# A change to a kernel

A Trainium2 kernel in raw Bass for eight cores. Each change is traced through the code before it is run; then its result is given, and at the end why.

## The inputs

From the reference program:

~~~python
kernel_name = 'mk_seq_postln_d1_jaxref_1024_2afbf0'
def setup_inputs(seed: int = 0):
    np.random.seed(seed)
    _w = jnp.asarray
    def _L0_attn_setup():
        import jax, jax.numpy as jnp
        import numpy as np
        EPS = 1e-06
        N_HEADS = 16
        def elu_feature_map(x):
            return jax.nn.elu(x) + 1.0
        key = jax.random.key(seed)
        ks = jax.random.split(key, 5)
        B, S, D = (4, 4096, 1024)
        scale = 1.0 / np.sqrt(D)
        x = jax.random.normal(ks[0], (B, S, D), dtype=jnp.float32)
        Wq = jax.random.normal(ks[1], (D, D), dtype=jnp.float32) * scale
        Wk = jax.random.normal(ks[2], (D, D), dtype=jnp.float32) * scale
        Wv = jax.random.normal(ks[3], (D, D), dtype=jnp.float32) * scale
        Wo = jax.random.normal(ks[4], (D, D), dtype=jnp.float32) * scale
        return {'x': x, 'Wq': Wq, 'Wk': Wk, 'Wv': Wv, 'Wo': Wo}
    _L0_attn_in = _L0_attn_setup()
    def _L0_ffn_setup():
        import jax, jax.numpy as jnp
        import numpy as np
        DIM = 1024
        HIDDEN = 3072
        SCALE = 1.0 / 127.0
        def _dequant(w_int, dtype):
            return w_int.astype(dtype) * jnp.asarray(SCALE, dtype)
        key = jax.random.key(seed)
        k_x, k_g, k_u, k_d = jax.random.split(key, 4)
        x = jax.random.normal(k_x, (4, 2048, DIM), dtype=jnp.float32)
        w_gate = jax.random.randint(k_g, (HIDDEN, DIM), -127, 128, dtype=jnp.int32)
        w_up = jax.random.randint(k_u, (HIDDEN, DIM), -127, 128, dtype=jnp.int32)
        w_down = jax.random.randint(k_d, (DIM, HIDDEN), -127, 128, dtype=jnp.int32)
        return {'x': x, 'w_gate': w_gate, 'w_up': w_up, 'w_down': w_down}
    _L0_ffn_in = _L0_ffn_setup()
    _d = {
        "L0_attn_x": _L0_attn_in["x"],
        "L0_attn_Wq": _L0_attn_in["Wq"],
        "L0_attn_Wk": _L0_attn_in["Wk"],
        "L0_attn_Wv": _L0_attn_in["Wv"],
        "L0_attn_Wo": _L0_attn_in["Wo"],
        "L0_ffn_w_gate": _L0_ffn_in["w_gate"],
        "L0_ffn_w_up": _L0_ffn_in["w_up"],
        "L0_ffn_w_down": _L0_ffn_in["w_down"],
    }
    _x0 = _d["L0_attn_x"]
    _d["L0_attn_x"] = jax.random.normal(jax.random.fold_in(jax.random.key(seed), 1), (16, 2048, 1024), dtype=_x0.dtype)
    del _x0
    return _d
~~~

## The kernel

This version passes the check below. Parts that the changes do not touch are left out, as marked.

~~~python
import contextlib
import numpy as np
import concourse.bass as bass
import concourse.mybir as mybir
from concourse.bass_utils import run_bass_kernel_spmd
F32 = mybir.dt.float32
BF16 = mybir.dt.bfloat16
I32 = mybir.dt.int32
AF = mybir.ActivationFunctionType
ALU = mybir.AluOpType
NCORES = 8
SEQ = 2048
NSEQ = 2
D = 1024
NJ = 8
# ... lines 16 to 18 left out
NM = 24
TOKENS = NSEQ * SEQ
TILE = 512
NT = TOKENS // TILE
TPS = SEQ // TILE
CPT = TILE // 128
NCH = SEQ // 128
NP = NJ // 2
INV127 = 1.0 / 127.0
EPS_ATTN = 1e-6
EPS_LN = 1e-5
SB0 = 2176
NLN = 6
NSTG = 3
# ... lines 33 to 38 stand in the diff
        o += [("K", t, c) for c in range(CPT)]
    for t in (0, 1):
        o += [("V", t, c) for c in range(CPT)]
    for t in (0, 1):
        o += [("Q", t, p) for p in range(NP)]
    for t in range(2, NT):
# ... lines 45 to 70 stand in the diff
    return o
def bank_places():
    place, used, last = {}, [0] * 4, -1
    wide = False
    for n, g in enumerate(tensor_order()):
        if g == ("A", 1, 0):
# ... lines 77 to 84 left out
def ln_places():
    place, slot = {}, {}
    free = list(range(NLN))
    for g in tensor_order():
        if g[0] in "OD":
            place[g] = len(place)
            if g[0] == "O":
                slot[g[1:]] = free.pop(0)
            else:
                free.append(slot[g[1:]])
    return place, slot
def build_program():
    nc = bass.Bass("TRN2", target_bir_lowering=False,
                   detect_race_conditions=False, dynamic_dma_scratch_size=2048)
    x_hbm = nc.dram_tensor("x", [TOKENS, D], F32, kind="ExternalInput")
    xt_hbm = nc.dram_tensor("xt", [NT, 128, NJ * TILE], F32, kind="ExternalInput")
    w_imgs = {n: nc.dram_tensor(n, [128, NJ * D], F32, kind="ExternalInput")
              for n in ("wq", "wk", "wv", "wo")}
    wi_imgs = {n: nc.dram_tensor(n, [NM, 128, D], I32, kind="ExternalInput")
               for n in ("wgi", "wui", "wdi")}
    out_hbm = nc.dram_tensor("out", [TOKENS, D], F32, kind="ExternalOutput")
    scr_gu = nc.dram_tensor("scr_gu", [NM, 128, 2 * D], BF16)
    scr_q = nc.dram_tensor("scr_q", [TPS, 128, NJ * TILE], BF16)
    place = bank_places()
    kq_no = kq_places()
    ln_no, ln_slot = ln_places()
    with contextlib.ExitStack() as ctx:
        E = ctx.enter_context
        def at(name, kb, shape, dtype):
# ... lines 114 to 119 stand in the diff
        wk = at("wk_sb", 64, [128, NJ, D], BF16)
        wv = at("wv_sb", 80, [128, NJ, D], BF16)
        wq = at("wq_sb", 96, [128, NJ, D], BF16)
        wd = at("wd_sb", 64, [128, NM, D], BF16)
        wo = at("wo_sb", 112, [128, NJ, D], BF16)
        wgu = at("wgu", 112, [128, 4, 2 * D], BF16)
        xT = at("xT", 128, [128, 3, NJ, TILE], BF16)
        h_fm = at("h_fm", 128, [128, NM, TILE], BF16)
        xt_stage = at("xt_stage", 152, [128, 2, D], F32)
        x_f32 = at("x_f32", 152, [128, 2, D], F32)
        v_tm = at("v_tm", 160, [128, 4, D], BF16)
        ln1T = at("ln1T", 160, [128, NJ, TILE], BF16)
        q_stage = at("q_stage", 168, [128, NP, 2, TILE], BF16)
        outb = at("outb", 168, [128, 2, D], F32)
        wst = at("wst", 176, [128, NSTG, D], F32)
        wbf = at("wbf", 188, [128, NSTG, D], BF16)
        texp = at("texp", 194, [128, 3, D], BF16)
        z_f32 = at("z_f32", 200, [128, D], F32)
        zbd = at("zbd", 204, [128, NSEQ, NJ, 128], BF16)
        kvt_bd = at("kvt_bd", 208, [128, NJ, 128], BF16)
        ksum = at("ksum", 210, [128, D], F32)
        ksum_bf = at("ksum_bf", 214, [128, D], BF16)
        silu_b = at("silu_b", 218, [128, 2, TILE], BF16)
        stats = at("stats", 220, [128, 4, 16], F32)
        consts = at("consts", 220.5, [128, 4], F32)
        ones = at("ones", 220.625, [128, HD], BF16)
        ln1_bf = [at(f"ln1_bf{i}", kb, [128, D], BF16)
                  for i, kb in enumerate((210, 212, 214, 216, 188, 190))]
        a_mat = (a_mat0, a_mat1)
        wst_i = wst[:].bitcast(I32)
        ps = [E(nc.psum_tensor(f"ps{i}", [128, D], F32)) for i in range(4)]
        def S(name):
            return E(nc.semaphore(name))
        pair_done = [S(f"pair_done{i}") for i in range(4)]
        pair_free = [S(f"pair_free{i}") for i in range(4)]
        pe_kv = S("pe_kv")
        dve_const, dve_xt, dve_w, dve_min = S("dve_const"), S("dve_xt"), S("dve_w"), S("dve_min")
        dve_kvt, dve_zbd, dve_rz = S("dve_kvt"), S("dve_zbd"), S("dve_rz")
        dve_bn, dve_var, dve_ln = S("dve_bn"), S("dve_var"), S("dve_ln")
# ... lines 159 to 164 stand in the diff
        d_wbf = [S(f"d_wbf{i}") for i in range(NSTG)]
        d_qst = [S(f"d_qst{i}") for i in range(NP)]
        d_ql = S("d_ql")
        d_x = [S(f"d_x{i}") for i in range(2)]
        d_lt = [S(f"d_lt{i}") for i in range(2)]
        d_out = [S(f"d_out{i}") for i in range(2)]
        d_gu = [S(f"d_gu{i}") for i in range(4)]
        def done(kind, t, i):
            p, n = place[kind, t, i]
            return pair_done[p], n + 1
        def freed(kind, t, i):
            p, n = place[kind, t, i]
            return pair_free[p], n + 1
# ... lines 178 to 196 stand in the diff
            def job(n):
                r = n % NSTG
# ... lines 199 to 204 stand in the diff
                    else:
                        if n < JOB_WD:
                            m, gi = divmod(n - JOB_GU, 2)
                            src = wi_imgs[("wgi", "wui")[gi]][m]
                        else:
                            src = wi_imgs["wdi"][n - JOB_WD]
                        e.dma_start(wst_i[:, r, :], src).then_inc(d_wst[r], 16)
                k = n - NSTG - JOB_GU
                if 0 <= k < 2 * NM:
                    m, gi = divmod(k, 2)
                    e.wait_ge(pool_w, JOB_GU + k + 1)
                    e.dma_start(scr_gu[m, :, gi * D:(gi + 1) * D], wbf[:, k % NSTG, :]
                                ).then_inc(d_wbf[k % NSTG], 16)
            def store_q(t, p):
                e.wait_ge(*freed("Q", t, p))
                e.dma_start(scr_q[t - TPS, :, p * D:(p + 1) * D],
                            q_stage[:, p, :, :].rearrange("p a b -> p (a b)")
                            ).then_inc(d_qst[p], 16)
            def load_q(t):
                e.wait_ge(*done("O", t - TPS, 3))
                for p in range(NP):
                    e.wait_ge(d_qst[p], 16 * (t - TPS + 1))
                e.dma_start(q_fm[:, t - TPS, :, :].rearrange("p a b -> p (a b)"),
                            scr_q[t - TPS]).then_inc(d_ql, 16)
            def load_x(t, c):
                n = 2 * t + c // 2
                if n:
                    pt, pc = (t, c - 2) if c >= 2 else (t - 1, c + 2)
                    e.wait_ge(dve_ln, ln_no["O", pt, pc] + 1)
                else:
                    e.wait_ge(dve_xt, 4 * NT)
                tok0 = t * TILE + c * 128
                e.dma_start(x_f32[:, c % 2, :], x_hbm[tok0:tok0 + 128, :]).then_inc(d_x[c % 2], 16)
            def transpose_ln1(t, c):
                n = 2 * t + c // 2
                e.wait_ge(dve_ln, ln_no["O", t, c] + 1)
                if t:
                    e.wait_ge(*done("G", t - 1, NM - 1))
# ... lines 243 to 248 left out
            def load_slab(t, m):
                if t == 0:
                    for k in (2 * m, 2 * m + 1):
                        e.wait_ge(d_wbf[k % NSTG], 16 * (k // NSTG + 1))
                if t or m >= 4:
                    e.wait_ge(*(done("G", t, m - 4) if m >= 4 else done("G", t - 1, NM - 4 + m)))
                else:
                    e.wait_ge(*done("A", 1, NJ - 1))
                e.dma_start(wgu[:, m % 4, :], scr_gu[m]).then_inc(d_gu[m % 4], 16)
            def store_out(t, c):
                e.wait_ge(dve_ln, ln_no["D", t, c] + 1)
                tok0 = t * TILE + c * 128
                e.dma_start(out_hbm[tok0:tok0 + 128, :], outb[:, c % 2, :]).then_inc(d_out[c % 2], 16)
            for s in range(4):
                load_xt(0, s)
                load_w(2 * s)
                load_w(2 * s + 1)
            for s in range(4):
# ... lines 267 to 321 stand in the diff
                for m in range(NM):
                    if m + 4 < NM:
                        load_slab(t, m + 4)
                    if t == 0 and n < JOB_WD + NM:
                        job(n)
                        n += 1
                    if t and m == 0:
                        store_out(t - 1, 2)
                    if t and m == 2:
                        store_out(t - 1, 3)
                    if t + 1 < NT and m in (3, 4):
                        load_x(t + 1, m - 3)
                    if m == 10 and TPS <= t + 2 < NT:
                        load_q(t + 2)
# ... lines 336 to 344 stand in the diff
                    transpose_ln1(t + 1, 2)
                    transpose_ln1(t + 1, 3)
                else:
                    for c in range(CPT):
                        store_out(t, c)
            e.wait_ge(d_out[0], 16 * 2 * NT)
            e.wait_ge(d_out[1], 16 * 2 * NT)
        def tensor_program(e):
            def claim(kind, t, i):
                p, n = place[kind, t, i]
                if n:
                    e.wait_ge(pair_free[p], n)
                if p == 3 and (kind, t, i) != ("K", 0, 3):
                    e.wait_ge(dve_kvt, 4)
                return ps[p], pair_done[p]
# ... lines 360 to 365 stand in the diff
                                      w[:, j, hl * 512:(hl + 1) * 512],
# ... lines 367 to 388 stand in the diff
                mm.then_inc(sem, 1)
            def kv(t, c):
                n = CPT * t + c
                e.wait_ge(*freed("K", t, c))
                e.wait_ge(*freed("V", t, c))
                if n == 0:
                    e.wait_ge(*freed("K", 0, 3))
                elif n == NCH:
                    e.wait_ge(dve_kvt, 2)
                for i in range(NJ):
                    mm = e.matmul(kv_ps[:, i * 128:(i + 1) * 128],
                                  v_tm[:, n % 4, i * 128:(i + 1) * 128],
                                  k_tm[:, n % 8, i * 128:(i + 1) * 128],
                                  start=(n % NCH == 0 and i % 4 == 0), stop=(n % NCH == NCH - 1),
                                  skip_group_check=True)
                mm.then_inc(pe_kv, 1)
            def s_group(s):
                out, sem = claim("S", s, 0)
                e.wait_ge(pool_ksb, s + 1)
                e.wait_ge(dve_const, 1)
                for i in range(NJ):
                    mm = e.matmul(out[:, i * HD:(i + 1) * HD], ksum_bf[:, i * 128:(i + 1) * 128],
                                  ones[:], start=True, stop=True)
                mm.then_inc(sem, 1)
            def a_group(s, i):
                out, sem = claim("A", s, i)
                e.wait_ge(dve_kvt, 2 * (s + 1))
                e.wait_ge(pool_w, NJ)
                for hl in range(2):
                    mm = e.matmul(out[:, hl * 512:(hl + 1) * 512], kvt_bd[:, i, :],
                                  wo[:, i, hl * 512:(hl + 1) * 512], start=True, stop=True)
                mm.then_inc(sem, 1)
            def z_group(t, p):
                s = t // TPS
                out, sem = claim("Z", t, p)
                if t < TPS:
                    e.wait_ge(*freed("Q", t, p))
                else:
                    e.wait_ge(d_ql, 16 * (t - TPS + 1))
                e.wait_ge(dve_zbd, 2 * (s + 1))
                for hl in range(2):
                    i = 2 * p + hl
                    mm = e.matmul(out[:, hl * 512:(hl + 1) * 512], zbd[:, s, i, :],
                                  q_fm[:, t % TPS, i, :], start=True, stop=True)
                mm.then_inc(sem, 1)
            def o_group(t, c):
                s = t // TPS
                out, sem = claim("O", t, c)
                e.wait_ge(pool_q, NP * (t + 1))
                e.wait_ge(*freed("A", s, NJ - 1))
                e.wait_ge(*freed("A", s, NJ - 2))
                for i in range(NJ):
                    for hl in range(2):
                        mm = e.matmul(out[:, hl * 512:(hl + 1) * 512],
                                      q_fm[:, t % TPS, i, c * 128:(c + 1) * 128],
                                      a_mat[s][:, i, hl * 512:(hl + 1) * 512],
                                      start=(i == 0), stop=(i == NJ - 1))
                mm.then_inc(sem, 1)
            def gu_group(t, m):
                out, sem = claim("G", t, m)
# ... lines 449 to 453 left out
                    for j in range(NJ):
                        mm = e.matmul(out[:, gi * 512:(gi + 1) * 512],
                                      wgu[:, m % 4, gi * D + j * 128:gi * D + (j + 1) * 128],
                                      ln1T[:, j, :], start=(j == 0), stop=(j == NJ - 1))
# ... lines 458 to 468 stand in the diff
                                      wd[:, m, hl * 512:(hl + 1) * 512],
                                      start=(m == 0), stop=(m == NM - 1))
# ... lines 471 to 480 stand in the diff
                                      xT[:, 0, j, c * 128:(c + 1) * 128],
                                      wk[:, j, hl * 512:(hl + 1) * 512],
                                      start=(j == 0), stop=(j == NJ - 1))
                    if j == NJ - 1:
                        mm.then_inc(pair_done[c], 1)
            for c in range(CPT):
                k_group(1, c)
            for c in range(CPT):
                v_group(0, c)
                if c:
                    kv(0, c - 1)
            for c in range(CPT):
                v_group(1, c)
                if c:
                    kv(1, c - 1)
                else:
                    kv(0, 3)
            for p in range(NP):
                q_group(0, p)
                if p == 0:
                    kv(1, 3)
            for p in range(NP):
                q_group(1, p)
# ... lines 504 to 547 stand in the diff
                    gu_group(t, m)
# ... lines 549 to 556 stand in the diff
                    o_group(t + 1, 3)
                    d_group(t, 2)
                    d_group(t, 3)
                else:
                    for c in range(CPT):
# ... lines 562 to 573 stand in the diff
                              w_stage[:, n % 8, :]).then_inc(dve_w, 1)
            def elu_fin(kind, t, i, out):
                n = kq_no[kind, t, i]
                p, u = place[kind, t, i]
# ... lines 578 to 582 left out
            def k_fin(t, c):
                n = CPT * t + c
# ... lines 585 to 587 left out
                elu_fin("K", t, c, k_tm[:, n % 8, :])
            def q_fin(t, p):
                if t < TPS:
                    out = q_fm[:, t, 2 * p:2 * p + 2, :]
                else:
                    out = q_stage[:, p, :, :]
                    if t > TPS:
                        e.wait_ge(d_qst[p], 16 * (t - TPS))
                elu_fin("Q", t, p, out.rearrange("p a b -> p (a b)"))
            def kvt_fin(s):
                e.wait_ge(pe_kv, NCH * (s + 1))
                if s:
                    e.wait_ge(*done("A", 0, NJ - 1))
# ... lines 601 to 605 left out
            def zbd_fin(s):
                p, u = place["S", s, 0]
                e.wait_ge(pair_done[p], u + 1)
                for b in range(2):
                    hs = slice(64 * b, 64 * b + 64)
                    cp = e.tensor_copy(zbd[hs, s, :, hs],
                                       ps[p][hs, 0:512].rearrange("p (i d) -> p i d", i=NJ))
                    cp.then_inc(dve_zbd, 1)
                e.wait_ge(dve_zbd, 2 * (s + 1))
                e.nop().then_inc(pair_free[p], 1)
            def recip(t, p, k):
                if k == 0:
                    e.wait_ge(*freed("Z", t, p))
# ... lines 619 to 631 left out
            def out_fin(t, c):
                p, u = place["O", t, c]
                x = x_f32[:, c % 2, :]
                e.wait_ge(d_x[c % 2], 16 * (2 * t + c // 2 + 1))
                e.wait_ge(pair_done[p], u + 1)
                e.scalar_tensor_tensor(x, ps[p][:], 1.0, x, ALU.mult, ALU.add
                                       ).then_inc(pair_free[p], 1)
                e.wait_ge(pair_free[p], u + 1)
                if t == 0 and c == 2:
                    e.wait_ge(*done("S", 1, 0))
                elif t == 0 and c == 0:
                    e.wait_ge(pool_ksb, 2)
                layer_norm(ln_no["O", t, c], x, ln1_bf[ln_slot[t, c]][:])
            def down_fin(t, c):
# ... lines 646 to 650 left out
                else:
                    for r in range(NP):
                        e.wait_ge(d_qst[r], 16 * TPS)
# ... lines 654 to 658 left out
            def h_fin(t, m):
                p, u = place["G", t, m]
                e.wait_ge(act_silu, NM * t + m + 1)
# ... lines 662 to 670 left out
            for s in range(4):
                cast_xt(0, s)
                cast_w(2 * s)
            for c in range(CPT):
                k_fin(0, c)
                cast_xt(1, c)
            for c in range(CPT):
                k_fin(1, c)
                cast_w(8 + 2 * c)
            for n in range(16, 24, 2):
                cast_w(n)
            for s in range(4):
# ... lines 683 to 718 stand in the diff
                    h_fin(t, m)
                    if t + 1 < NT:
                        for m0, p in Z_AT.items():
# ... lines 722 to 729 stand in the diff
                    out_fin(t + 1, 3)
                    down_fin(t, 2)
                    down_fin(t, 3)
                else:
                    for c in range(CPT):
                        down_fin(t, c)
        def scalar_program(e):
            def cast_w(n):
                e.wait_ge(d_w[n % 8], 16 * (n // 8 + 1))
                e.activation((wk, wv, wq)[n // 8][:, n % 8, :], w_stage[:, n % 8, :],
                             AF.Copy).then_inc(act_w, 1)
            def expo(kind, t, i):
                n = kq_no[kind, t, i]
                p, u = place[kind, t, i]
                e.wait_ge(pair_done[p], u + 1)
                if n >= 3:
                    before = [g for g, k in kq_no.items() if k == n - 3][0]
                    e.wait_ge(*freed(*before))
                e.activation(texp[:, n % 3, :], ps[p][:], AF.Exp).then_inc(act_exp, 1)
            def v_fin(t, c):
                n = CPT * t + c
                p, u = place["V", t, c]
# ... lines 752 to 755 left out
            def a_fin(s, i):
                p, u = place["A", s, i]
                e.wait_ge(pair_done[p], u + 1)
# ... lines 759 to 764 stand in the diff
                e.wait_ge(pair_done[p], u + 1)
                n = NP * t + i
                if n:
# ... lines 768 to 770 left out
            def silu(t, m):
                n = NM * t + m
                p, u = place["G", t, m]
                e.wait_ge(pair_done[p], u + 1)
                if n >= 2:
                    e.wait_ge(*(freed("G", t, m - 2) if m >= 2 else freed("G", t - 1, NM - 2 + m)))
# ... lines 777 to 780 left out
            for c in range(CPT):
                expo("K", 0, c)
            for c in range(CPT):
                expo("K", 1, c)
                cast_w(9 + 2 * c)
            for c in range(CPT):
                v_fin(0, c)
                cast_w(17 + 2 * c)
            for c in range(CPT):
                v_fin(1, c)
            for t in (0, 1):
                for p in range(NP):
                    expo("Q", t, p)
            for t in range(2, NT):
                if t == TPS:
                    e.wait_ge(dve_const, 1)
# ... lines 797 to 818 stand in the diff
            for t in range(NT):
                for m in range(NM):
                    silu(t, m)
                    if t + 1 < NT and m in Z_AT:
                        z_fin(t + 1, Z_AT[m])
        def gpsimd_program(e):
            def add_k(t, c):
                n = CPT * t + c
                e.wait_ge(*freed("K", t, c))
# ... lines 828 to 835 left out
            def ksum_fin(s):
                e.wait_ge(pool_ks, NCH * (s + 1))
                if s:
                    e.wait_ge(*done("S", 0, 0))
# ... lines 840 to 846 stand in the diff
                    k = n - JOB_GU
                    if k >= NSTG:
                        e.wait_ge(d_wbf[k % NSTG], 16 * (k // NSTG))
                    e.tensor_copy(wbf[:, k % NSTG, :], wst_i[:, r, :]).then_inc(pool_w, 1)
                else:
                    m = n - JOB_WD
                    if m == 0:
                        e.wait_ge(*done("K", NT - 1, 3))
                    elif m == 8:
                        e.wait_ge(*done("V", NT - 1, 3))
                    elif m == 16:
                        e.wait_ge(*done("Q", NT - 1, 3))
                    e.tensor_copy(wd[:, m, :], wst_i[:, r, :]).then_inc(pool_w, 1)
            def scale_q(t, p):
                n = NP * t + p
                e.wait_ge(dve_rz, 4 * (n + 1))
                qp = q_fm[:, t % TPS, 2 * p:2 * p + 2, :].rearrange("p a b -> p (a b)")
                e.tensor_tensor(qp, qp, z_f32[:], ALU.mult).then_inc(pool_q, 1)
            def rstd(kind, t, c):
                n = ln_no[kind, t, c]
                st = stats[:, n % 4, :]
                e.wait_ge(dve_var, n + 1)
                e.tensor_tensor(st[:, 15:16], st[:, 14:15], consts[:, 1:2], ALU.pow
                                ).then_inc(pool_rstd, 1)
# ... lines 871 to 901 stand in the diff
                if t + 1 < NT:
                    for p in range(NP):
                        if t == 0:
                            for k in range(5):
                                if n < JOB_WD + NM:
# ... lines 907 to 914 stand in the diff
                    rstd("O", t + 1, 3)
                    rstd("D", t, 2)
                    rstd("D", t, 3)
                else:
                    for c in range(CPT):
                        rstd("D", t, c)
# ... lines 921 to 930 left out
def kernel(L0_attn_x, L0_attn_Wq, L0_attn_Wk, L0_attn_Wv, L0_attn_Wo,
# ... lines 932 to 940 left out
    imgs = {
# ... lines 942 to 945 left out
        "wgi": np.ascontiguousarray(
            wg.T.reshape(NJ, 128, NM, 128).transpose(2, 1, 0, 3).reshape(NM, 128, D)),
        "wui": np.ascontiguousarray(
            wu.T.reshape(NJ, 128, NM, 128).transpose(2, 1, 0, 3).reshape(NM, 128, D)),
        "wdi": np.ascontiguousarray(wd.T.reshape(NM, 128, D)),
# ... lines 951 to 953 left out
    for c in range(NCORES):
        xc = X[NSEQ * c:NSEQ * (c + 1)].reshape(TOKENS, D)
        im = {"x": np.ascontiguousarray(xc),
              "xt": np.ascontiguousarray(
                  xc.reshape(NT, TILE, NJ, 128).transpose(0, 3, 2, 1)
                  .reshape(NT, 128, NJ * TILE))}
# ... lines 960 to 967 left out
~~~

## The check

Each version is built for the chip and then run in the instruction-level simulator with its race detector on. The run must end, and the outputs must be finite and agree with the reference within bounds. A version can fail by a data race, a semaphore race, a deadlock, NaN or inf, wrong values, a read of memory that it has not written, or a refusal by the build. The simulator fills memory that was never written with NaN and refuses most reads of bytes that still belong to an earlier tile.

## Change 1, to the kernel above

~~~diff
--- before.py
+++ after.py
@@ -33,6 +33,8 @@
 Z_AT = {1: 0, 6: 1, 11: 2, 16: 3}
 JOB_GU = NJ
 JOB_WD = NJ + 2 * NM
+def jobs_in(t):
+    return {2: 9, 3: 9, 4: 10, 5: 6, 6: 6, 7: 7}[t]
 def tensor_order():
     o = []
     for t in (0, 1):
@@ -45,26 +47,30 @@
         for c in range(CPT):
             o.append(("K", t, c))
             if t == TPS:
-                if c == 0:
-                    o.append(("S", 0, 0))
-                o += [("A", 0, 2 * c), ("A", 0, 2 * c + 1)]
+                o.append(("A", 0, c))
         for c in range(CPT):
             o.append(("V", t, c))
             if t >= TPS and c == 0:
                 o.append(("Z", 0, t - TPS))
-        if t < NT - 2:
-            o += [("Q", t, p) for p in range(NP)]
-    o += [("Q", 6, 0), ("Q", 6, 1), ("A", 1, 0), ("A", 1, 1), ("O", 0, 0), ("A", 1, 2),
-          ("A", 1, 3), ("Q", 6, 2), ("A", 1, 4), ("A", 1, 5), ("O", 0, 1), ("A", 1, 6),
-          ("A", 1, 7), ("Q", 6, 3), ("S", 1, 0), ("O", 0, 2), ("Q", 7, 0), ("O", 0, 3),
-          ("Q", 7, 1), ("Q", 7, 2), ("Q", 7, 3)]
+        if t <= TPS:
+            for p in range(NP):
+                o.append(("Q", t, p))
+                if t == TPS - 1 and p == 2:
+                    o.append(("S", 0, 0))
+                if t == TPS:
+                    o.append(("A", 0, 4 + p))
+    o += [("Q", 5, 0), ("Q", 5, 1), ("A", 1, 0), ("Q", 5, 2), ("A", 1, 1), ("Q", 5, 3),
+          ("S", 1, 0), ("A", 1, 2), ("Q", 6, 0), ("A", 1, 3), ("O", 0, 0), ("A", 1, 4),
+          ("Q", 6, 1), ("A", 1, 5), ("O", 0, 1), ("A", 1, 6), ("Q", 6, 2), ("A", 1, 7),
+          ("O", 0, 2), ("Q", 6, 3), ("O", 0, 3)]
+    o += [("Q", 7, p) for p in range(NP)]
     for t in range(NT):
         for m in range(NM):
             o.append(("G", t, m))
             if t + 1 < NT and m in Z_AT:
                 o.append(("Z", t + 1, Z_AT[m]))
         if t + 1 < NT:
-            o += [("D", t, 0), ("O", t + 1, 0), ("O", t + 1, 1), ("D", t, 1),
+            o += [("O", t + 1, 0), ("D", t, 0), ("O", t + 1, 1), ("D", t, 1),
                   ("O", t + 1, 2), ("O", t + 1, 3), ("D", t, 2), ("D", t, 3)]
         else:
             o += [("D", t, c) for c in range(CPT)]
@@ -114,6 +120,7 @@
             return nc.alloc_sbuf_tensor_at(name, shape, dtype, offset=SB0 + int(kb * 1024))
         w_stage = at("w_stage", 0, [128, 8, D], F32)
         q_fm = at("q_fm", 0, [128, TPS, NJ, TILE], BF16)
+        xt_early = at("xt_early", 32, [128, 4, D], F32)
         a_mat0 = at("a_mat0", 32, [128, NJ, D], BF16)
         k_tm = at("k_tm", 48, [128, 8, D], BF16)
         a_mat1 = at("a_mat1", 48, [128, NJ, D], BF16)
@@ -159,6 +166,7 @@
         act_w, act_exp, act_silu = S("act_w"), S("act_exp"), S("act_silu")
         pool_ks, pool_ksb, pool_w = S("pool_ks"), S("pool_ksb"), S("pool_w")
         pool_q, pool_rstd = S("pool_q"), S("pool_rstd")
+        d_xe = [S(f"d_xe{i}") for i in range(4)]
         d_xt = [S(f"d_xt{i}") for i in range(2)]
         d_w = [S(f"d_w{i}") for i in range(8)]
         d_wst = [S(f"d_wst{i}") for i in range(NSTG)]
@@ -178,19 +186,29 @@
         def bank_pair(kind, t, i):
             return ps[place[kind, t, i][0]]
         kv_ps = ps[3]
+        def xt_place(t, s):
+            if t in (0, 2, 3):
+                return xt_early[:, s, :], d_xe[s], 16 * (1, 0, 2, 3)[t]
+            if t == 1 and s >= 2:
+                return wst[:, s - 2, :], d_wst[s - 2], 16
+            return xt_stage[:, s % 2, :], d_xt[s % 2], 16 * (1 if t == 1 else 2 * (t - TPS) + s // 2 + 2)
+        def wst_loads(n):
+            return n // NSTG + 1 + (1 if n % NSTG < 2 else 0)
+        def w_cast(n):
+            return (dve_w if n % 2 == 0 else act_w), n // 2 + 1
         def sync_program(e):
             def load_xt(t, s):
-                n = 4 * t + s
-                if n >= 2:
-                    e.wait_ge(dve_xt, n - 1)
-                e.dma_start(xt_stage[:, n % 2, :], xt_hbm[t, :, s * D:(s + 1) * D]
-                            ).then_inc(d_xt[n % 2], 16)
+                buf, sem, value = xt_place(t, s)
+                if t in (2, 3):
+                    e.wait_ge(dve_xt, (1 if t == 2 else 9) + s)
+                elif t == TPS and s < 2:
+                    e.wait_ge(dve_xt, 4 + s + 1)
+                elif t >= TPS:
+                    e.wait_ge(dve_xt, 4 * t + s - 1)
+                e.dma_start(buf, xt_hbm[t, :, s * D:(s + 1) * D]).then_inc(sem, 16)
             def load_w(n):
                 if n >= 8:
-                    if n % 2 == 0:
-                        e.wait_ge(dve_w, n // 2 - 3)
-                    else:
-                        e.wait_ge(act_w, n // 2 - 3)
+                    e.wait_ge(*w_cast(n - 8))
                 img = w_imgs[("wk", "wv", "wq")[n // 8]]
                 e.dma_start(w_stage[:, n % 8, :], img[:, (n % 8) * D:(n % 8 + 1) * D]
                             ).then_inc(d_w[n % 8], 16)
@@ -199,6 +217,8 @@
                 if n < JOB_WD + NM:
                     if n >= NSTG:
                         e.wait_ge(pool_w, n - NSTG + 1)
+                    elif n < 2:
+                        e.wait_ge(dve_xt, 7 + n)
                     if n < JOB_GU:
                         e.dma_start(wst[:, r, :], w_imgs["wo"][:, n * D:(n + 1) * D]
                                     ).then_inc(d_wst[r], 16)
@@ -267,55 +287,59 @@
                 load_xt(1, s)
             for n in range(8, 24):
                 load_w(n)
-            load_xt(2, 0)
-            load_xt(2, 1)
+            for s in range(4):
+                load_xt(2, s)
             for n in range(3):
-                job(n)
-            load_xt(2, 2)
-            load_xt(2, 3)
-            for n in range(3, 12):
                 job(n)
             for s in range(4):
                 load_xt(3, s)
-            n = 12
-            for t in range(2, NT - 2):
-                for c in range(CPT):
-                    load_xt(t + 2, c)
-                    if t > TPS:
-                        store_q(t - 1, c)
-                    for k in range(3):
-                        if n < JOB_WD + NSTG:
-                            job(n)
-                            n += 1
-            for c in range(NP):
-                store_q(5, c)
+            load_xt(4, 0)
+            load_xt(4, 1)
+            for n in range(3, 9):
+                job(n)
+            n = 9
+            for t in range(2, NT):
+                if t <= 5:
+                    load_xt(t + 2, 2)
+                    load_xt(t + 2, 3)
+                for k in range(3):
+                    job(n + k)
+                if t <= TPS:
+                    load_xt(t + 3, 0)
+                    load_xt(t + 3, 1)
+                elif t == TPS + 1:
+                    for p in range(NP):
+                        store_q(TPS, p)
+                for k in range(3, jobs_in(t)):
+                    job(n + k)
+                n += jobs_in(t)
             load_x(0, 0)
             load_x(0, 1)
-            job(59)
-            job(60)
+            for p in range(NP):
+                job(56 + 3 + p)
+                store_q(5, p)
+            job(63)
+            job(64)
+            for m in range(2):
+                load_slab(0, m)
             store_q(6, 0)
-            job(61)
-            store_q(6, 1)
-            job(62)
-            job(63)
-            store_q(6, 2)
+            job(65)
             transpose_ln1(0, 0)
             load_x(0, 2)
-            job(64)
-            job(65)
-            for m in range(4):
+            store_q(6, 1)
+            for m in range(2, 4):
                 load_slab(0, m)
-            store_q(6, 3)
+            job(66)
             transpose_ln1(0, 1)
             load_x(0, 3)
-            job(66)
+            store_q(6, 2)
             job(67)
             transpose_ln1(0, 2)
-            store_q(7, 0)
+            store_q(6, 3)
             job(68)
             transpose_ln1(0, 3)
             job(69)
-            for p in range(1, NP):
+            for p in range(NP):
                 store_q(7, p)
             n = 70
             for t in range(NT):
@@ -336,9 +360,9 @@
                 if t + 1 < NT:
                     for m in range(4):
                         load_slab(t + 1, m)
-                    store_out(t, 0)
                     transpose_ln1(t + 1, 0)
                     load_x(t + 1, 2)
+                    store_out(t, 0)
                     transpose_ln1(t + 1, 1)
                     load_x(t + 1, 3)
                     store_out(t, 1)
@@ -360,6 +384,10 @@
             def project(kind, t, c, w):
                 out, sem = claim(kind, t, c)
                 for j in range(NJ):
+                    if kind == "K" and c == 0 and j % 2 == 0:
+                        e.wait_ge(dve_xt, 4 * t + j // 2 + 1)
+                    if kind == "V" and t == 0 and c == 0:
+                        e.wait_ge(*w_cast(8 + j))
                     for hl in range(2):
                         mm = e.matmul(out[:, hl * 512:(hl + 1) * 512],
                                       xT[:, t % 3, j, c * 128:(c + 1) * 128],
@@ -367,22 +395,16 @@
                                       start=(j == 0), stop=(j == NJ - 1))
                 mm.then_inc(sem, 1)
             def k_group(t, c):
-                if c == 0:
-                    e.wait_ge(dve_xt, 4 * (t + 1))
                 project("K", t, c, wk)
             def v_group(t, c):
-                if t == 0 and c == 0:
-                    e.wait_ge(dve_w, 8)
-                    e.wait_ge(act_w, 8)
                 project("V", t, c, wv)
             def q_group(t, p):
-                if t == 0 and p == 0:
-                    e.wait_ge(dve_w, 12)
-                    e.wait_ge(act_w, 12)
                 out, sem = claim("Q", t, p)
                 for hl in range(2):
                     i = 2 * p + hl
                     for j in range(NJ):
+                        if t == 0 and p == 0 and hl == 0:
+                            e.wait_ge(*w_cast(16 + j))
                         mm = e.matmul(out[:, hl * 512:(hl + 1) * 512],
                                       wq[:, j, i * 128:(i + 1) * 128], xT[:, t % 3, j, :],
                                       start=(j == 0), stop=(j == NJ - 1))
@@ -458,11 +480,11 @@
                 mm.then_inc(sem, 1)
             def d_group(t, c):
                 out, sem = claim("D", t, c)
-                if c == 0:
-                    for m in range(NM - 4, NM):
-                        e.wait_ge(*freed("G", t, m))
+                if t == 0 and c == 0:
                     e.wait_ge(pool_w, JOB_WD + NM)
                 for m in range(NM):
+                    if c == 0 and m >= NM - 4:
+                        e.wait_ge(*freed("G", t, m))
                     for hl in range(2):
                         mm = e.matmul(out[:, hl * 512:(hl + 1) * 512],
                                       h_fm[:, m, c * 128:(c + 1) * 128],
@@ -471,10 +493,7 @@
                 mm.then_inc(sem, 1)
             for j in range(NJ):
                 e.wait_ge(dve_xt, j // 2 + 1)
-                if j % 2 == 0:
-                    e.wait_ge(dve_w, j // 2 + 1)
-                else:
-                    e.wait_ge(act_w, j // 2 + 1)
+                e.wait_ge(*w_cast(j))
                 for c in range(CPT):
                     for hl in range(2):
                         mm = e.matmul(ps[c][:, hl * 512:(hl + 1) * 512],
@@ -504,44 +523,48 @@
             for t in range(2, NT):
                 for c in range(CPT):
                     k_group(t, c)
-                    if t == NT - 1 and c == 0:
+                    if t > TPS + 1 and c == 0:
                         kv(t - 1, 3)
                     if t == TPS:
-                        if c == 0:
-                            s_group(0)
-                        a_group(0, 2 * c)
-                        a_group(0, 2 * c + 1)
+                        a_group(0, c)
                 for c in range(CPT):
                     v_group(t, c)
                     if c:
                         kv(t, c - 1)
                     elif t >= TPS:
                         z_group(0, t - TPS)
-                if t < NT - 2:
+                if t <= TPS:
                     for p in range(NP):
                         q_group(t, p)
                         if p == 0:
                             kv(t, 3)
+                        if t == TPS - 1 and p == 2:
+                            s_group(0)
+                        if t == TPS:
+                            a_group(0, 4 + p)
+            q_group(5, 0)
+            kv(7, 3)
+            q_group(5, 1)
+            a_group(1, 0)
+            q_group(5, 2)
+            a_group(1, 1)
+            q_group(5, 3)
+            s_group(1)
+            a_group(1, 2)
             q_group(6, 0)
-            kv(7, 3)
+            a_group(1, 3)
+            o_group(0, 0)
+            a_group(1, 4)
             q_group(6, 1)
-            a_group(1, 0)
-            a_group(1, 1)
-            o_group(0, 0)
-            a_group(1, 2)
-            a_group(1, 3)
-            q_group(6, 2)
-            a_group(1, 4)
             a_group(1, 5)
             o_group(0, 1)
             a_group(1, 6)
+            q_group(6, 2)
             a_group(1, 7)
+            o_group(0, 2)
             q_group(6, 3)
-            s_group(1)
-            o_group(0, 2)
-            q_group(7, 0)
             o_group(0, 3)
-            for p in range(1, NP):
+            for p in range(NP):
                 q_group(7, p)
             for t in range(NT):
                 for m in range(NM):
@@ -549,8 +572,8 @@
                     if t + 1 < NT and m in Z_AT:
                         z_group(t + 1, Z_AT[m])
                 if t + 1 < NT:
+                    o_group(t + 1, 0)
                     d_group(t, 0)
-                    o_group(t + 1, 0)
                     o_group(t + 1, 1)
                     d_group(t, 1)
                     o_group(t + 1, 2)
@@ -562,12 +585,12 @@
                         d_group(t, c)
         def vector_program(e):
             def cast_xt(t, s):
-                n = 4 * t + s
-                e.wait_ge(d_xt[n % 2], 16 * (n // 2 + 1))
+                buf, sem, value = xt_place(t, s)
+                e.wait_ge(sem, value)
                 if t >= 3:
                     e.wait_ge(*done("Q", t - 3, 3))
                 e.tensor_copy(xT[:, t % 3, 2 * s:2 * s + 2, :].rearrange("p a b -> p (a b)"),
-                              xt_stage[:, n % 2, :]).then_inc(dve_xt, 1)
+                              buf).then_inc(dve_xt, 1)
             def cast_w(n):
                 e.wait_ge(d_w[n % 8], 16 * (n // 8 + 1))
                 e.tensor_copy((wk, wv, wq)[n // 8][:, n % 8, :],
@@ -683,36 +706,40 @@
                 cast_xt(2, s)
             for p in range(NP):
                 q_fin(0, p)
+            for s in range(4):
+                cast_xt(3, s)
             for p in range(NP):
                 q_fin(1, p)
-                cast_xt(3, p)
+            cast_xt(4, 0)
+            cast_xt(4, 1)
             for t in range(2, NT):
                 for c in range(CPT):
                     k_fin(t, c)
-                    if t + 2 < NT:
-                        cast_xt(t + 2, c)
-                    if t == TPS and c == 0:
-                        zbd_fin(0)
+                if t + 2 < NT:
+                    cast_xt(t + 2, 2)
+                    cast_xt(t + 2, 3)
                 if t >= TPS:
                     for k in range(4):
                         recip(0, t - TPS, k)
-                if t < NT - 2:
+                if t <= TPS:
                     for p in range(NP):
                         q_fin(t, p)
                         if t == TPS - 1 and p == 1:
                             kvt_fin(0)
-            q_fin(6, 0)
+                    if t == TPS - 1:
+                        zbd_fin(0)
+                    cast_xt(t + 3, 0)
+                    cast_xt(t + 3, 1)
+            q_fin(5, 0)
             kvt_fin(1)
-            q_fin(6, 1)
-            out_fin(0, 0)
-            q_fin(6, 2)
-            out_fin(0, 1)
-            q_fin(6, 3)
+            q_fin(5, 1)
+            q_fin(5, 2)
+            q_fin(5, 3)
             zbd_fin(1)
-            out_fin(0, 2)
-            q_fin(7, 0)
-            out_fin(0, 3)
-            for p in range(1, NP):
+            for c in range(CPT):
+                q_fin(6, c)
+                out_fin(0, c)
+            for p in range(NP):
                 q_fin(7, p)
             for t in range(NT):
                 for m in range(NM):
@@ -722,8 +749,8 @@
                             if 1 <= m - m0 <= 4:
                                 recip(t + 1, p, m - m0 - 1)
                 if t + 1 < NT:
+                    out_fin(t + 1, 0)
                     down_fin(t, 0)
-                    out_fin(t + 1, 0)
                     out_fin(t + 1, 1)
                     down_fin(t, 1)
                     out_fin(t + 1, 2)
@@ -759,6 +786,8 @@
                 if s:
                     e.wait_ge(pe_kv, 2 * NCH)
                     e.wait_ge(pool_ks, 2 * NCH)
+                elif i == 0:
+                    e.wait_ge(dve_xt, 4 * TPS)
                 e.activation(a_mat[s][:, i, :], ps[p][:], AF.Copy).then_inc(pair_free[p], 1)
             def z_fin(t, i):
                 p, u = place["Z", t, i]
@@ -797,22 +826,31 @@
                 for c in range(CPT):
                     expo("K", t, c)
                     if t == TPS:
-                        a_fin(0, 2 * c)
-                        a_fin(0, 2 * c + 1)
+                        a_fin(0, c)
                 for c in range(CPT):
                     v_fin(t, c)
                     if t >= TPS and c == 0:
                         z_fin(0, t - TPS)
-                if t < NT - 2:
+                if t <= TPS:
                     for p in range(NP):
                         expo("Q", t, p)
+                        if t == TPS:
+                            a_fin(0, 4 + p)
+            expo("Q", 5, 0)
+            expo("Q", 5, 1)
+            a_fin(1, 0)
+            expo("Q", 5, 2)
+            a_fin(1, 1)
+            expo("Q", 5, 3)
+            a_fin(1, 2)
             expo("Q", 6, 0)
+            a_fin(1, 3)
+            a_fin(1, 4)
             expo("Q", 6, 1)
-            for i in range(4):
-                a_fin(1, i)
+            a_fin(1, 5)
+            a_fin(1, 6)
             expo("Q", 6, 2)
-            for i in range(4, NJ):
-                a_fin(1, i)
+            a_fin(1, 7)
             expo("Q", 6, 3)
             for p in range(NP):
                 expo("Q", 7, p)
@@ -840,7 +878,7 @@
                 e.tensor_copy(ksum_bf[:], ksum[:]).then_inc(pool_ksb, 1)
             def cast_job(n):
                 r = n % NSTG
-                e.wait_ge(d_wst[r], 16 * (n // NSTG + 1))
+                e.wait_ge(d_wst[r], 16 * wst_loads(n))
                 if n < JOB_GU:
                     e.tensor_copy(wo[:, n, :], wst[:, r, :]).then_inc(pool_w, 1)
                 elif n < JOB_WD:
@@ -871,31 +909,30 @@
             for t in (0, 1):
                 for c in range(CPT):
                     add_k(t, c)
-            for n in range(12):
+            for n in range(9):
                 cast_job(n)
-            n = 12
+            n = 9
             for t in range(2, NT):
                 for c in range(CPT):
                     add_k(t, c)
                     if c == CPT - 1 and t % TPS == TPS - 1:
                         ksum_fin(t // TPS)
-                    for k in range(3):
-                        if n < JOB_WD:
-                            cast_job(n)
-                            n += 1
+                    else:
+                        cast_job(n)
+                        n += 1
+                for k in range(3, jobs_in(t)):
+                    cast_job(n)
+                    n += 1
                 if t >= TPS:
                     scale_q(0, t - TPS)
-            for n in range(JOB_WD, JOB_WD + 4):
+            for n in range(JOB_WD, JOB_WD + 8):
                 cast_job(n)
             rstd("O", 0, 0)
-            for n in range(JOB_WD + 4, JOB_WD + 7):
-                cast_job(n)
+            cast_job(JOB_WD + 8)
             rstd("O", 0, 1)
-            for n in range(JOB_WD + 7, JOB_WD + 9):
-                cast_job(n)
+            cast_job(JOB_WD + 9)
             rstd("O", 0, 2)
-            for n in range(JOB_WD + 9, JOB_WD + 11):
-                cast_job(n)
+            cast_job(JOB_WD + 10)
             rstd("O", 0, 3)
             n = JOB_WD + 11
             for t in range(NT):
@@ -907,8 +944,8 @@
                                     cast_job(n)
                                     n += 1
                         scale_q(t + 1, p)
+                    rstd("O", t + 1, 0)
                     rstd("D", t, 0)
-                    rstd("O", t + 1, 0)
                     rstd("O", t + 1, 1)
                     rstd("D", t, 1)
                     rstd("O", t + 1, 2)
~~~

### Trace

1. Hunks in order.
 - `jobs_in(t)`: 9, 9, 10, 6, 6, 7 cast jobs for t = 2..7.
 - `tensor_order`: A, S, Q, O places move; this changes the PSUM pair sequence.
 - `xt_early` at 32 KB, 4 slots of 4 KB (32..48), the bytes of `a_mat0`. New sems `d_xe[4]`.
 - `xt_place`, `wst_loads`, `w_cast`; `load_xt`, `load_w`, `job` waits.
 - Sync order; `project`, `q_group`, `d_group` waits; tensor order; vector order; `a_fin` wait; scalar order; `cast_job` count; gpsimd order.

2. SBUF map. `w_stage` is 8 x 4 KB = 0..32, `xt_early` 32..48, `k_tm` 48..64. `xt_early` overlaps only `a_mat0` (8 x 2 KB = 16 KB). `q_fm` 4 x 8 KB = 0..32 does not touch it. No growth in total.

3. `xt_place` values. t=0: `d_xe[s]` 16; t=2: 32; t=3: 48. t=1, s=0,1: `d_xt[s]` 16; s=2,3: `wst[0..1]`, `d_wst[0..1]` 16. t=4, s=0,1: 2*0+0+2=2, 32; s=2,3: 48; t=5: 64, 80. Each count matches one load per slot in order.

4. DVE cast order: xt0 (dve_xt 1..4), xt1 (5..8), xt2 (9..12), xt3 (13..16), xt4 s0,s1 (17,18), then in t=2 xt4 s2,s3 (19,20), xt5 s0,s1 (21,22); t=3: xt5 s2,s3, xt6 s0,s1; t=4: xt6 s2,s3, xt7 s0,s1; t=5: xt7 s2,s3. The order stays monotone, 4t+s+1.

5. Load waits. t=2 slot s: `1+s`, the cast of xt0 slot s. t=3: `9+s`, cast xt2 slot s, right. t=4, s<2: `4+s+1`, cast of xt1 slot s, the previous stage user. t>=4 otherwise: `4*t+s-1`: t=4,s=2 gives 17, cast (4,0), right. t=5,s=0: 19, cast (4,2), right. `load_x(0,·)` into the overlapping `x_f32` waits `dve_xt` 32 (n=0 for c=0,1), all casts.

6. `job(n)` for n=0,1 waits 7,8: casts (1,2),(1,3) read wst 0,1. `wst_loads(0)`=2, (1)=2, (2)=1, (3)=3: right. `job(n)` n>=NSTG waits `pool_w` n-2. Sole user of `d_wst` otherwise is load_xt(1,2/3); the second increment on the slot is gated by a cast that waited for the first. `d_wst[2]` has no extra.

7. `xT` WAR: cast t>=3 waits `done("Q", t-3, 3)`. Cast (3,·) on DVE now comes after `q_fin(0,p)`, so Q(0,3) is done. Cast (4,0) waits Q(1,3), after `q_fin(1,·)`. In t=2 cast (4,2) follows k_fin(2), fine. Cast (5,0) comes after q_fin(2,·): slot 5%3=2, needs Q(2,3) done. t=3: cast (6,0) needs Q(3,3): after q_fin(3). t=4: cast (7,0) needs Q(4,3). Slot sharing: xT(5) and xT(2) are slot 2. Now Q(5,·), Q(6,·), Q(7,·) are computed after V(7): slots 2, 0, 1 stay, since nothing loads beyond 7. xT(5) slot 2 is last written by 5; 6 slot 0, 7 slot 1. Good. `h_fm` at 128..152 overlaps xT and is written by `h_fin(0,·)`, whose lines are partly left out; DVE has by then done q_fin(7,·), meaning all Q done.

8. Does cast (5,0), at the end of t=2, deadlock? It needs load (5,0), wait 19 = cast (4,2), earlier on DVE. Sync in t=2 issues load_xt(4,2), (4,3), jobs 9..11, load_xt(5,0), (5,1). Load (4,2) waits 17, met before the loop. Jobs 9..11 wait `pool_w` 7..9, which the gpsimd prologue of 9 casts gives. Load (5,0) waits 19, met after k_fin(2). Jobs 12..17 then wait `pool_w` 10..15. Gpsimd in t=2: add_k 0, cast 9, add_k 1, cast 10, add_k 2, cast 11, add_k 3, casts 12..17. Total 9, equal to `jobs_in(2)`. Sync at t=3 begins load_xt(5,2): wait 21, cast (5,0) at end of DVE t=2. Job(17) needs cast 14, which needs only job 14 and add_k(2,·). No cycle.

9. Gpsimd at t=3: c==3 runs ksum_fin, three casts, then 3..8: nine. t=7 likewise with 7. Sums: 9+9+9+10+6+6+7 = 56 = JOB_WD (8+48). Sync: n reaches 56, but job(n) issues jobs ahead of casts? Sync issues jobs 0..8 before the loop, then to 55 by t=7, then 56+3.. . Jobs 56, 57, 58 would need issuing. Sync order: 9 before the loop, then 47 more gives 0..55, and the next is `job(56 + 3 + p)` = 59.. So 56..58 appear missing. Yet `job(n)` has a body defined with `r = n % NSTG` and, further on, `k = n - NSTG - JOB_GU` for the store of an earlier cast; left-out lines none here except the ones shown.

10. Correction to step 9 by recounting: `for n in range(3): job(n)` gives 0..2, `for n in range(3, 9): job(n)` gives 3..8. In the loop `jobs_in` gives 9, 9, 10, 6, 6, 7 = 47, and 9+47 = 56. Jobs 9..55 are issued, then 59..62, 63, 64. The gap 56, 57, 58 must be settled against gpsimd. 11. Cast 56 is the first of `for n in range(JOB_WD, JOB_WD + 8)`. It waits `d_wst[2]` (56 % 3 = 2) for `16 * wst_loads(56)` = 16 * 19 = 304. Slot 2 receives jobs 2, 5, ..., 53: 18 loads, 288. `load_xt(1, ·)` adds only to slots 0 and 1. The nineteenth load of slot 2 would be job 56, which has no issue, or job 59, which sits next on the queue.

12. Does job 59 supply it? `e.wait_ge(pool_w, n - NSTG + 1)` gives `pool_w` >= 57. `pool_w` is incremented by `cast_job` alone and stands at 56 after cast 55. Cast 56 supplies 57 and itself waits for 304. Sync waits for gpsimd and gpsimd for sync. The old loop avoided this with `if n < JOB_WD + NSTG`, running from 12 to 58 before `job(59)`; the new loop ends at 55.

13. The same gap drops stores: `k = n - NSTG - JOB_GU` for n = 56, 57, 58 is 45, 46, 47, the last writes to `scr_gu`. The waits on `d_wbf` for those would stay unmet as well.

14. Could anything fail earlier? `a_fin(0, 0)` waits `dve_xt` 16, so casts (3,·) have read `xt_early` before `a_mat0` is written over it. Later `a_fin(0, i)` follow on ACT. `load_w(8..23)` waits `w_cast(n-8)`: for n=8, `dve_w` 1, the reader of slot 0; for n=9, `act_w` 1. Right.

15. Finer waits: `project` K for c==0 waits `4t + j//2 + 1` at even j, covering the two j's of one cast. V(0,0) waits `w_cast(8+j)` per j, and later V groups follow on the same queue. Q(0,0) waits `w_cast(16+j)` in hl=0, covering hl=1. `d_group` waits `pool_w` 80 only at t=0, which persists; the G waits at m>=20 come before the reads of those `h_fm` rows.

16. Order on the engines before the stall. `zbd_fin(0)` after q_fin(3,3) needs S(0), issued after q_group(3,2), needing `pool_ksb` 1 from `ksum_fin(0)`, which follows add_k(3,3). `kvt_fin(0)` after q_fin(3,1) needs kv(3,3), issued after q_group(3,0). A(0,c) follows in t=4. The deferred kv(5,3) and kv(6,3) run after K(6,0), K(7,0); the `k_fin` and `v_fin` reuse waits are in left-out lines. `store_q(4,p)` is issued in sync t=5, before `q_fin(5,p)` waits `d_qst[p]` 16. No earlier failure appears in the printed lines.

17. Weighing. The gap at jobs 56..58 is certain on every schedule: sync stops at `job(59)` with `pool_w` at 56, gpsimd stops at `cast_job(56)` with `d_wst[2]` at 288. `store_q(5, 0)` is behind job 59, so `q_fin(6, 0)` waits `d_qst[0]` 32 for ever, and the other engines follow. The unread reuse waits are only possible earlier faults. The forecast is a hang.

Verdict before the run: it deadlocks (chance of passing: 3 in 100).

### Result

The version deadlocked.

~~~text
DeadlockException: Deadlock detected!
simulate(): machine quiescent with 5 timeline(s) still parked — deadlock:
  Core 0: PL waits for SP, SP waits for PL.
  Core 0: PL is stuck at I-12290 (EventSemaphore, just before kernel.py:897): d_wst2 (Sem143) is 288 and must be >= 304. SP I-394 (DMACopy, kernel.py:231) would add 16, but comes 1 instruction after I-393, where SP is stuck; 6 more instructions would add to it.
  Core 0: SP is stuck at I-393 (EventSemaphore, just before kernel.py:231): pool_w (Sem124) is 56 and must be >= 57. PL I-12292 (TensorCopy, kernel.py:897) would add 1, but comes 2 instructions after I-12290, where PL is stuck; 27 more instructions would add to it.
  Core 0: ACT is stuck at I-11330 (EventSemaphore, just before kernel.py:791): pair_done0 (Sem100) is 34 and must be >= 35. PE I-3189 (Matmult, kernel.py:440) would add 1, but comes 23 instructions after I-3166, where PE is stuck; 73 more instructions would add to it.
  Core 0: DVE is stuck at I-9659 (EventSemaphore, just before kernel.py:602): d_qst0 (Sem147) is 16 and must be >= 32. SP I-396 (DMACopy, kernel.py:240) would add 16, but comes 3 instructions after I-393, where SP is stuck; 2 more instructions would add to it.
  Core 0: PE is stuck at I-3166 (EventSemaphore, just before kernel.py:464): pool_q (Sem125) is 3 and must be >= 4. PL I-12300 (TensorTensor, kernel.py:902) would add 1, but comes 10 instructions after I-12290, where PL is stuck; 28 more instructions would add to it.
~~~

## Trying a fix

Steps 10 to 12 found the missing jobs: SP waits in job(59) for pool_w 57 at 56, PL in cast_job(56) for d_wst2 304 at 288. Step 9 miscounts gpsimd. The new `else:` also casts at c == 3 except for t = 3 and 7, and `range(3, jobs_in(t))` adds the rest, so t = 2, 4, 5, 6 cast one too many. The loop covers 9 to 59, not 9 to 55. PE's pool_q line confirms it: four casts, 56 to 59, precede scale_q(0, 3), hence pool_q 3. They would then be cast again by `range(JOB_WD, JOB_WD + 8)`. A repair needs both halves: jobs 56, 57, 58 on sync before job 59, which also stores k = 45 to 47, and three casts among c, none at c == 3, so that both loops end at 55.

~~~diff
--- before.py
+++ after.py
@@ -314,4 +314,6 @@
                     job(n + k)
                 n += jobs_in(t)
+            for n in range(JOB_WD, JOB_WD + NSTG):
+                job(n)
             load_x(0, 0)
             load_x(0, 1)
@@ -918,5 +920,5 @@
                     if c == CPT - 1 and t % TPS == TPS - 1:
                         ksum_fin(t // TPS)
-                    else:
+                    elif c < CPT - 1:
                         cast_job(n)
                         n += 1
~~~

Jobs 56 to 58 wait for pool_w 54 to 56, which casts 53 to 55 supply inside the t = 7 loop. Job 56 brings d_wst2 to 304, and each later job follows its cast once. Load 59 then follows cast 56. No buffer is added. The early load_slab(0, 0) waits for A(1, 7), whose predecessors need only jobs up to 64. The remaining risk is a reordered reuse wait in left-out lines that the deadlock hid. Chance of passing: 84 in 100.

The patched version passed the check.

The patch cures both counts and keeps the change; the patched version was not run on a chip. Neither hunk was run alone. `load_x(0, 0)` and `load_x(0, 1)` now queue behind job 58's wait for `pool_w` 56. The forecast's "each later job follows its cast once" is false: a job's load precedes its own cast and follows the cast three before it. No further place shows as broken.

## Why change 1 failed

A queue that refills `NSTG` slots must issue every job once, and the casting queue must cast every job once in the same order. The rule comes from the `pool_w` and `d_wst` waits in `job` and `cast_job`. Before the change, the guards `n < JOB_WD + NSTG` on sync and `n < JOB_WD` on gpsimd ended the loops at jobs 58 and 55, since each loop had calls enough to reach its guard.

The second rule is that a table of totals and the loop that spends it must agree. `range(3, jobs_in(t))` presumes three casts from the loop over `c`. With only the missing jobs added, casts 56 to 59 would run twice (not run).

A chip would hang too: the Trainium skill's page on debugging hangs names unsatisfiable semaphore waits as a cause.

The trace in hindsight. The trace's forecast of a hang was right. Steps 11 and 12 decided it with the slot count and the wait of job 59.

Step 8, "Total 9, equal to `jobs_in(2)`", is false: c = 3 also casts at t = 2, giving 10. Step 9's "9+9+9+10+6+6+7 = 56" is false for gpsimd: 9+10+9+11+7+7+7 = 60. Step 11's "Cast 56 is the first of" the later range is false: it is reached at t = 7.

The message's 28 remaining `pool_w` increments, 4+11+13, show the surplus as well. Step 16 touched left-out reuse waits; the patched version passes the check with them, so the check found no fault there.

To carry over. When a capped job loop is replaced by a per-tile table, list the job numbers issued and cast on each queue, last tile and special branches included, and check that both lists cover every number once and that each load is queued ahead of every wait that needs its own cast.
